# A change to a kernel

A Trainium2 kernel in raw Bass. Each change is traced through the code before it is run; then its result is given, and at the end why.

## The inputs

From the reference program:

~~~python
kernel_name = 'mk_sandwich_d1_jaxref_r4_69f4ca'
~~~

The reference program's inputs, by name, type and shape:

~~~text
L0_attn_x: float32 [32, 512, 256]
L0_attn_Wq: float32 [256, 256]
L0_attn_bq: float32 [256]
L0_attn_Wk: float32 [256, 64]
L0_attn_bk: float32 [64]
L0_attn_Wv: float32 [256, 64]
L0_attn_bv: float32 [64]
L0_attn_Wo: float32 [256, 256]
L0_attn_bo: float32 [256]
L0_ffn_gate_w: float32 [256, 16]
L0_ffn_gate_b: float32 [16]
L0_ffn_shared_wg: float32 [256, 128]
L0_ffn_shared_wu: float32 [256, 128]
L0_ffn_shared_wd: float32 [128, 256]
L0_ffn_experts_wg: float32 [16, 256, 128]
L0_ffn_experts_wu: float32 [16, 256, 128]
L0_ffn_experts_wd: float32 [16, 128, 256]
~~~

## The kernel

This version passes the check below. Parts that the changes do not touch are left out, as marked.

~~~python
from contextlib import ExitStack
import numpy as np
import concourse.bass as bass
from concourse import mybir
F32 = mybir.dt.float32
BF16 = mybir.dt.bfloat16
I32 = mybir.dt.int32
U32 = mybir.dt.uint32
ALU = mybir.AluOpType
ACT = mybir.ActivationFunctionType
AX_X = mybir.AxisListType.X
P = 128
B, T, D = 32, 512, 256
NT = T // P
NC = D // P
H, G, DH = 16, 4, 16
HG = H // G
E, I = 16, 128
# ... lines 19 to 27 left out
SPLIT_AT = EARLY_FINALS = 20
TILES = [(n * T * 2 + E * (P - 1)) // P for n in (SPLIT_AT, B - SPLIT_AT)]
ALL_TILES = sum(TILES)
STRIDE = max(SPLIT_AT, B - SPLIT_AT) * T + P
LIST = E * STRIDE + P
# ... lines 33 to 40 stand in the diff
RSQRT_SEED = float(0x5F3759DF)
MAX_UNITS = [(0, 0, 4, 128, 128), (1, 0, 4, 256, 256), (2, 0, 2, 384, 512), (2, 2, 2, 384, 512),
             (3, 0, 2, 512, 512), (3, 2, 2, 512, 512)]
EXP_UNITS = [(0, h, 1) for h in range(HG)] + [(1, h, 1) for h in range(HG)] + [(2, 0, 2), (2, 2, 2), (3, 0, 4)]
# ... lines 45 to 71 left out
SIDE = {
# ... lines 73 to 105 left out
    "plan_limits": (1, 6),
# ... lines 107 to 120 left out
    order = []
# ... lines 122 to 150 left out
def count_of(steps):
    numbers = {}
    for c in TURNS:
        for _, step, arg, ahead in TURN:
# ... lines 155 to 160 left out
def first_of_tail(steps, numbers):
    return min(numbers[step, arg, c + ahead] for c in (B, B + 1) for _, step, arg, ahead in TURN
               if step in steps and has(step, c + ahead))
D_TAIL = first_of_tail(FOR_DVE, D_NO)
# ... lines 165 to 171 stand in the diff
TAIL_TILES = {(B, 0): [7, 8, 9, 10], (B, 1): list(range(11)), (B, 2): list(range(11)), (B, 3): list(range(11)),
              (B + 1, 0): list(range(11)), (B + 1, 1): list(range(5))}
def tail_tiles():
    slots = [(c, (g, e)) for (c, g), es in TAIL_TILES.items() for e in es]
    return {slot: t for t, slot in enumerate(slots)}
TILE_IN = tail_tiles()
class Pause:
    def __init__(self, eng, cell, zeros=None, done=None):
        self.eng, self.cell, self.zeros, self.done = eng, cell[:, 0:1], zeros, done
    def __call__(self, number=None, later=False):
        if self.done is None:
            self.eng.memset(self.cell, 0.0)
            return
        if later:
            self.eng.wait_ge(self.done, number)
        self.eng.tensor_tensor(self.cell, self.zeros, self.zeros, ALU.add).then_inc(self.done, 1)
class Steps:
    def __init__(self, eng, sem, per):
        self.eng, self.sem, self.per = eng, sem, per
    def begin(self, n):
        self.base, self.c = self.per * n, 0
    def did(self, ins):
        ins.then_inc(self.sem, 1)
        self.c += 1
    def settle(self):
        self.eng.wait_ge(self.sem, self.base + self.c)
# ... lines 198 to 208 left out
def rsqrt_refine(dve, steps, out, work):
    for _ in range(3):
# ... lines 211 to 214 left out
        steps.did(dve.scalar_tensor_tensor(out=out, in0=work[0], scalar=1.5, in1=out, op0=ALU.add, op1=ALU.mult))
# ... lines 216 to 219 left out
def layer(nc, a, out):
    ctx = ExitStack()
    with ctx:
        def sb(name, shape, dt=F32):
            return ctx.enter_context(nc.sbuf_tensor(name, shape, dt))
        def sem(name):
            return ctx.enter_context(nc.semaphore(name))
# ... lines 227 to 231 left out
        sorted_dram = [dram(f"sorted_dram{k}", [LIST, ROW]) for k in range(2)]
        y_dram = dram("y_dram", [2 * TOKENS + ALL_TILES * P, D])
# ... lines 234 to 237 left out
        rope = sb("rope", [P, 4, T])
# ... lines 239 to 242 left out
        wgu = sb("wgu", [P, E + 1, NC, 2 * I])
# ... lines 244 to 248 left out
        before = sb("before", [P, P], BF16)
        ones_bf = sb("ones_bf", [P, P], BF16)
        iota_e = sb("iota_e", [P, E])
# ... lines 252 to 259 stand in the diff
        weights_in = sem("weights_in")
        consts = sem("consts")
        experts_in = sem("experts_in")
# ... lines 263 to 269 stand in the diff
def programs(nc, a, out, v):
    (q_stack_dram, k_stack_dram, h2_dram, sorted_dram) = (
        v[n] for n in ("q_stack_dram", "k_stack_dram", "h2_dram", "sorted_dram"))
    (wq, wkv, bq, bk, rope, wo, bo, gate_w, act_bias, wgu, wd) = (
        v[n] for n in ("wq", "wkv", "bq", "bk", "rope", "wo", "bo", "gate_w", "act_bias", "wgu", "wd"))
    (ident, ident_bf, mask_max, mask_exp, before, ones_bf, iota_e, token) = (
# ... lines 276 to 283 stand in the diff
    with ctx:
        def sb(name, shape, dt=F32):
            return ctx.enter_context(nc.sbuf_tensor(name, shape, dt))
        def psum(name, shape):
            return ctx.enter_context(nc.psum_tensor(name, shape, F32))
        def sem(name):
            return v["keep"].enter_context(nc.semaphore(name))
# ... lines 291 to 316 left out
        h2 = sb("h2", [P, 2, NT, ROW])
# ... lines 318 to 326 left out
        top_at = sb("top_at", [P, NT, 8], U32)
        expert = sb("expert", [P, NT, 2])
# ... lines 329 to 333 left out
        slot = [sb(f"slot{k}", [P, NT, 2], U32) for k in range(2)]
        routed_pos = sb("routed_pos", [P, NT, 2])
        tile_ends, tiles_of, jumps, spare = (sb(n, [P, E]) for n in ("tile_ends", "tiles_of", "jumps", "spare"))
        tiles_i = sb("tiles_i", [P, E], I32)
        past, jumped = sb("past", [P, TQ, E]), sb("jumped", [P, TQ, E])
# ... lines 339 to 371 left out
        plan_steps, planned = sem("plan_steps"), sem("planned")
# ... lines 373 to 376 left out
    block = v["keep"].enter_context(nc.Block())
    @block.sync
    def _(sp):
        tile_turn, rest_of_experts = sync_experts(sp)
        loads = [(wq[:, :, :, :].rearrange("p c o n -> p c (o n)"), a["wq"].rearrange("(c p) n -> p c n", p=P)),
                 (wkv[:, :, :], a["wkv"].rearrange("(c p) n -> p c n", p=P)),
                 (bq[:, :], a["bq"]), (bk[:, :], a["bk"]), (rope[:, :, :], a["rope"])]
# ... lines 384 to 388 left out
        for dst, src in loads:
            sp.dma_start(dst, src).then_inc(weights_in, 16)
        assert len(loads) == N_LOADS
        def load_expert(e):
            if e >= 1:
                sp.wait_ge(doubled, e + 1)
            gate, up, down = (a["eg"][e], a["eu"][e], a["ed"][e]) if e < E else (a["sg"], a["su"], a["sd"])
            sp.dma_start(wgu[:, e, :, 0:I], gate.rearrange("(c p) n -> p c n", p=P)).then_inc(experts_in, 16)
            sp.dma_start(wgu[:, e, :, I:], up.rearrange("(c p) n -> p c n", p=P)).then_inc(experts_in, 16)
            sp.dma_start(wd[:, e, :], down).then_inc(experts_in, 16)
        def store_parts(b, unit):
# ... lines 400 to 404 left out
            for part in range(PARTS):
                if unit < 2:
                    half = slice(unit * DH // 2, (unit + 1) * DH // 2)
                    dst = q_stack_dram[b % 2, Q_BLOCKS[part], half].rearrange("k d h t -> (d h) k t")
# ... lines 409 to 414 left out
                sp.dma_start(dst, src.unsqueeze(1).to_broadcast([src.shape[0], copies, T])) \
# ... lines 416 to 442 left out
        for c in TURNS:
            for at, step, arg, ahead in TURN:
# ... lines 445 to 460 left out
                if at == SIDE["store_q1"] and exists(c + 2):
                    store_parts(c + 2, 1)
                if at == SIDE["store_k"] and exists(c + 2):
# ... lines 464 to 474 stand in the diff
    def _(pool):
        prepare_experts, tile_turn, rest_of_experts = gpsimd_experts(pool)
        pause = Pause(pool, pool_cell, zero_col[0:1, 0:1], paused)
        pool.memset(ident[:, :], 0.0).then_inc(consts, 1)
        pool.memset(ident_bf[:, :], 0.0).then_inc(consts, 1)
        pool.memset(mask_max[:, :], 0.0).then_inc(consts, 1)
        pool.memset(mask_exp[:, :], 0.0).then_inc(consts, 1)
        pool.memset(before[:, :], 0.0).then_inc(consts, 1)
        pool.memset(ones_bf[:, :], 1.0).then_inc(consts, 1)
        pool.memset(zero_col[:, :], 0.0).then_inc(consts, 1)
        pool.memset(counts[:, NT, :], 0.0).then_inc(consts, 1)
        pool.memset(zero_heads[:, :, :], 0.0).then_inc(consts, 1)
        pool.memset(eps[:, :], EPS).then_inc(consts, 1)
        pool.memset(minus_half[:, :], -0.5).then_inc(consts, 1)
        pool.wait_ge(consts, 11)
        for m in (ident, ident_bf):
            pool.affine_select(out=m[:, :], in_=m[:, :], compare_op=ALU.not_equal, fill=1.0, base=0,
                               pattern=[[-1, P]], channel_multiplier=1).then_inc(consts, 1)
        pool.affine_select(out=mask_max[:, :], in_=mask_max[:, :], compare_op=ALU.is_ge, fill=MASKED,
                           base=0, pattern=[[-1, P]], channel_multiplier=1).then_inc(consts, 1)
        pool.affine_select(out=mask_exp[:, :], in_=mask_exp[:, :], compare_op=ALU.is_ge, fill=MASKED,
                           base=0, pattern=[[1, P]], channel_multiplier=-1).then_inc(consts, 1)
        pool.affine_select(out=before[:, :], in_=before[:, :], compare_op=ALU.is_ge, fill=1.0,
                           base=0, pattern=[[-1, P]], channel_multiplier=1).then_inc(consts, 1)
# ... lines 499 to 506 stand in the diff
        pool.iota(token[:, :], pattern=[[P, NT]], base=0, channel_multiplier=1,
                  allow_small_or_imprecise_dtypes=True).then_inc(consts, 1)
        def split(b, unit, stage):
# ... lines 510 to 521 left out
            if stage:
                k = stage - 1
                steps.did(pool.tensor_tensor(parts[k], r, zero_col[0:n, :].to_broadcast([n, T]), ALU.add))
                steps.settle()
                steps.did(pool.tensor_tensor(parts[2] if k == 1 else r, r, parts[k], ALU.subtract))
            elif unit == 0:
                steps.did(pool.tensor_tensor(r, roped_q[:, 0, 0, :], roped_q[:, 1, 1, :], ALU.subtract))
# ... lines 529 to 532 left out
        def split_max(b, pair):
# ... lines 534 to 545 left out
            steps.did(pool.tensor_tensor(negmax_rest[:, :, :], src, parts[0], ALU.subtract))
# ... lines 547 to 549 left out
            steps.did(pool.tensor_tensor(parts[2], negmax_rest[:, :, :], parts[1], ALU.subtract))
            steps.end()
        def root(kind, b, used):
# ... lines 553 to 572 left out
                root_steps_of.settle()
                pool.tensor_tensor(h2_std[:, b, :], var[:, :], out, ALU.mult)
                pool.tensor_tensor(h2_mean[:, b, :], moments[:, kind, :, 0], zero_heads[:, 0, 0:NT], ALU.add)
            root_steps_of.did(pool.tensor_tensor(guess[:, :], moments[:, kind, :, 0], out, ALU.mult))
# ... lines 577 to 590 stand in the diff
                pause(b, b >= 1)
            for k in range(2):
                pool.indirect_dma_start(
                    out=sorted_dram[b // SPLIT_AT][:, :], in_=h2[:, k, j, :], in_offset=None,
                    out_offset=bass.IndirectOffsetOnAxis(ap=slot[b % 2][:, j, k:k + 1], axis=0),
                ).then_inc(scattered[b % 2], 16)
        def divide(b, g):
# ... lines 598 to 601 left out
            pool.tensor_tensor(heads[:, :, g % 2 * DH:(g % 2 + 1) * DH], by_token[:, :, 0:DH],
                               inverse[:, :].unsqueeze(2).to_broadcast([P, T // 32, DH]), ALU.mult) \
                .then_inc(heads_ready, 1)
        root_steps_of = Steps(pool, root_steps, 0)
        root_steps_of.base = root_steps_of.c = 0
        for c in TURNS:
            for at, step, arg, ahead in TURN:
# ... lines 609 to 613 left out
                if step != "side":
                    continue
                if exists(c - 2):
# ... lines 617 to 624 stand in the diff
                    if at == SIDE["root_proj"]:
                        root(LN_PROJ, c - 1, proj_normed)
                    if at == SIDE["root_2"]:
# ... lines 628 to 630 left out
                if exists(c + 2) and c + 2 > 0:
# ... lines 632 to 636 left out
                            split(c + 2, 1, stage)
                    for stage in range(3):
                        if at == SIDE["split2" + "abc"[stage]]:
# ... lines 640 to 646 stand in the diff
    def _(pe):
        tile_turn, rest_of_experts = tensor_experts(pe)
        pe.wait_ge(consts, N_CONSTS)
# ... lines 650 to 691 left out
        def for_dve(step, arg, b):
# ... lines 693 to 696 left out
            if step in ("qe", "kk"):
                if step == "qe" and arg == 0:
                    if b == 0:
                        pe.wait_ge(weights_in, 16 * N_LOADS)
# ... lines 701 to 717 left out
            elif step == "pl":
                part = PLAN_AT.index(b)
                pe.wait_ge(planned, part + 1)
                for w in ((0, 1), (2,))[arg]:
                    for q in range(TQ):
                        at = (w % 2 * TQ + q) * P
                        ins = pe.transpose(ps[:, at:at + P], tile_plan[:, part, w, q:q + 1].to_broadcast([P, P]),
                                           ident[:, :])
            ins.then_inc(d_full, 1)
        def for_act(step, arg, b):
# ... lines 728 to 739 left out
            elif step == "rg":
                pe.wait_ge(doubled, 1)
# ... lines 742 to 760 left out
        for c in TURNS:
            for at, step, arg, ahead in TURN:
                b = c + ahead
                if step == "side" and (c, at) in TILE_IN:
                    tile_turn(TILE_IN[c, at])
# ... lines 766 to 771 left out
                elif step == "P":
                    weigh(b, *arg)
                elif step in FOR_DVE:
# ... lines 775 to 781 stand in the diff
    def _(act):
        tile_turn, rest_of_experts = scalar_experts(act)
        def double_weights(e):
            act.wait_ge(experts_in, 16 * 3 * (e + 1))
            act.activation(wgu[:, e], wgu[:, e], ACT.Copy, scale=2.0).then_inc(doubled, 1)
# ... lines 787 to 824 left out
        def take_v_t(b):
            number = D_NO["kk", 0, b]
            if b == 0:
                act.wait_ge(weights_in, 16 * N_LOADS)
# ... lines 829 to 831 left out
        def normalise(kind, dst, src, b, part, done):
# ... lines 833 to 837 left out
            if part:
                ins.then_inc(done, 1)
        for c in TURNS:
            for at, step, arg, ahead in TURN:
                b = c + ahead
                if step == "side":
                    if c == -3 and at == (3, 10):
                        act.wait_ge(weights_in, 16 * N_LOADS)
                        act.activation(gate_w[:, :, :], gate_w[:, :, :], ACT.Copy, scale=2.0).then_inc(doubled, 1)
# ... lines 847 to 859 left out
                    if (c, at) in TILE_IN:
                        tile_turn(TILE_IN[c, at])
                elif not exists(b):
                    continue
                elif step == "E":
                    exp(b, *arg)
                elif step in FOR_ACT:
# ... lines 867 to 873 stand in the diff
    def _(dve):
        take_plan, split_rows, tile_turn, rest_of_experts = vector_experts(dve)
        pause = Pause(dve, dve_cell)
        dve.memset(ks[KR:P, :, :, :], 1.0).then_inc(stack_ones, 1)
        dve.wait_ge(consts, N_CONSTS)
# ... lines 879 to 899 left out
        def reduce_max(b, g, u):
# ... lines 901 to 907 left out
            dve.tensor_reduce(negmax[:, g // 2, j, at:at + nh], src, AX_X, ALU.max, negate=True) \
                .then_inc(d_taken, 1)
        def take(step, arg, b):
# ... lines 911 to 913 left out
            if step == "qe":
                if arg == 0 and b == 0:
                    dve.wait_ge(weights_in, 16 * N_LOADS)
                if arg == 0 and b >= 1:
                    dve.wait_ge(split_steps, SPLITS * (3 * b - 2) + 1)
                dve.scalar_tensor_tensor(out=roped_q[:, arg, :, :], in0=ps.unsqueeze(1).to_broadcast([P, 2, T]),
                                         scalar=bq[:, arg:arg + 1], in1=rope[:, 0:2, :],
                                         op0=ALU.add, op1=ALU.mult).then_inc(d_taken, 1)
            elif step == "kk":
# ... lines 923 to 925 left out
                for dst, src, k in ((roped_k[:, 0, :], both, 2), (roped_k[even, 1, :], odd, 3)):
                    dve.scalar_tensor_tensor(out=dst, in0=ps[src, :], scalar=bk[src, :], in1=rope[src, k, :],
                                             op0=ALU.add, op1=ALU.mult)
                dve.wait_ge(v_t_ready, b + 1)
                dve.scalar_tensor_tensor(out=roped_k[odd, 1, :], in0=ps[even, :], scalar=bk[even, :],
                                         in1=rope[even, 3, :], op0=ALU.add, op1=ALU.mult).then_inc(d_taken, 1)
            elif step == "op":
                dve.tensor_tensor(proj[:, 2 * arg:2 * arg + 2, :], ps.rearrange("p (j n) -> p j n", j=2),
                                  bo[:, :].unsqueeze(1).to_broadcast([P, 2, D]), ALU.add) \
# ... lines 935 to 963 left out
        def name_choice(b):
# ... lines 965 to 970 left out
            route.did(dve.tensor_copy(expert[:, :, :], top_at[:, :, 0:2]))
            route.did(dve.reciprocal(top_sum[:, :], top_sum[:, :]))
        def weigh_choice(b):
            route.settle()
            for k in range(2):
                route.did(dve.tensor_tensor(h2[:, k, :, D + 1], top[:, :, k], top_sum[:, :], ALU.mult))
                route.did(dve.tensor_scalar(h2[:, k, :, D].bitcast(I32), token[:, :], 2.0, float(k),
                                           ALU.mult, ALU.add))
            for k in range(2):
                route.did(dve.tensor_tensor(onehot[:, :, k, :], iota_e[:, :].unsqueeze(1).to_broadcast([P, NT, E]),
                                           expert[:, :, k].unsqueeze(2).to_broadcast([P, NT, E]),
# ... lines 982 to 985 left out
        def first_split(unit):
# ... lines 987 to 989 left out
            first = Steps(dve, split_steps, 3 * SPLITS)
            first.begin(0)
            first.c = SPLITS * unit
            first.settle()
            if unit == 0:
                dve.wait_ge(d_taken, D_NO["qe", 1, 0] + 1)
                first.did(dve.tensor_tensor(r, roped_q[:, 0, 0, :], roped_q[:, 1, 1, :], ALU.subtract))
            elif unit == 1:
                first.did(dve.tensor_tensor(r, roped_q[:, 0, 1, :], roped_q[:, 1, 0, :], ALU.add))
            else:
                dve.wait_ge(d_taken, D_NO["kk", 0, 0] + 1)
                first.did(dve.tensor_tensor(r, roped_k[:, 0, :], roped_k[:, 1, :], ALU.add))
            for k in range(2):
                first.settle()
                first.did(dve.tensor_copy(parts[k], r))
                first.settle()
                first.did(dve.tensor_tensor(parts[2] if k == 1 else r, r, parts[k], ALU.subtract))
        def count(ps, number, b):
            if b not in (0, SPLIT_AT):
                route.did(dve.tensor_copy(counts[:, 0, :], counts[:, NT, :]))
            else:
                route.did(dve.memset(counts[:, 0, :], 0.0))
            for j in range(NT):
                route.settle()
                route.did(dve.tensor_tensor(counts[:, j + 1, :], counts[:, j, :],
                                           ps[:, (NT + j) * E:(NT + j + 1) * E], ALU.add))
            route.settle()
            dve.tensor_tensor(place[:, :, :], ps[:, 0:NT * E].rearrange("p (j e) -> p j e", j=NT),
                              counts[:, 0:NT, :], ALU.add).then_inc(d_taken, 1)
# ... lines 1019 to 1024 left out
            route.did(dve.tensor_reduce(routed_pos[:, :, :], placed[:, :, :, :], AX_X, ALU.add))
# ... lines 1026 to 1028 left out
            route.did(dve.tensor_scalar(token[:, :], token[:, :], float(T), None, ALU.add))
            route.settle()
            dve.scalar_tensor_tensor(out=slot[b % 2][:, :, :], in0=expert[:, :, :], scalar=float(STRIDE),
# ... lines 1032 to 1034 left out
        plan = Steps(dve, plan_steps, PLAN_STEPS)
        def do(ins):
            plan.did(ins)
            plan.settle()
        def plan_ends(half):
            plan.begin(half)
            do(dve.tensor_scalar(tiles_i[:, :], counts[:, NT, :], float(P - 1), None, ALU.add))
            do(dve.tensor_scalar(tiles_i[:, :], tiles_i[:, :], 7, None, ALU.arith_shift_right))
            do(dve.tensor_copy(tiles_of[:, :], tiles_i[:, :]))
            src, dst = tiles_of, jumps
            for k in (1, 2, 4, 8):
# ... lines 1046 to 1078 stand in the diff
                b = c + ahead
                if step == "side":
                    if c - 2 in (SPLIT_AT - 1, B - 1):
                        if at == SIDE["plan_ends"]:
                            plan_ends((c - 2) // SPLIT_AT)
                        if at == SIDE["plan_tiles"]:
                            plan_tiles((c - 2) // SPLIT_AT)
                        if at == SIDE["plan_limits"]:
                            plan_limits((c - 2) // SPLIT_AT)
# ... lines 1088 to 1120 left out
                    if (c, at) in TILE_IN:
                        tile_turn(TILE_IN[c, at])
# ... lines 1123 to 1130 left out
                elif step in FOR_DVE:
                    take(step, arg, b)
                    if b == 0 and step == "qe" and arg == 1:
                        first_split(0)
# ... lines 1135 to 1147 stand in the diff
    with ctx:
        def sb(name, shape, dt=F32):
            return ctx.enter_context(nc.sbuf_tensor(name, shape, dt))
        def psum(name, shape):
            return ctx.enter_context(nc.psum_tensor(name, shape, F32))
        def sem(name):
            return v["keep"].enter_context(nc.semaphore(name))
        wgu, wd, ident, zero_col, row_no = (v[n] for n in ("wgu", "wd", "ident", "zero_col", "row_no"))
        h2_std, h2_mean, tile_plan = v["h2_std"], v["h2_mean"], v["tile_plan"]
        sorted_dram, y_dram, h2_dram = (v[n] for n in ("sorted_dram", "y_dram", "h2_dram"))
        plan_row = sb("plan_row", [1, 2, 2, TQ * P], I32)
        limits = sb("limits", [P, TQ * P])
        below = sb("below", [P, TQ * P])
        keep = sb("keep", [P, 2, TQ * P], I32)
        aside = sb("aside", [P, 2, TQ * P], I32)
        own_row = sb("own_row", [P, 2, TQ * P])
        rows = sb("rows", [P, RD, ROW])
        rows_t = sb("rows_t", [P, 2, NC, P])
        gate = sb("gate", [P, 2, P])
# ... lines 1167 to 1187 left out
        numbered, kept = sem("numbered"), sem("kept")
# ... lines 1189 to 1209 left out
    def part_of_tile(t):
        return (0, t) if t < TILES[0] else (1, t - TILES[0])
# ... lines 1212 to 1226 left out
    def sync_experts(sp):
        def load_rows(t):
# ... lines 1229 to 1231 left out
                sp.wait_ge(d_taken, D_NO["pl", 0, PLAN_AT[0]] + 1)
            if t == TILES[0]:
                sp.wait_ge(d_taken, D_NO["pl", 0, PLAN_AT[1]] + 1)
# ... lines 1235 to 1242 stand in the diff
                sp.wait_ge(named, t - RD + 1)
            sp.dma_start(rows[:, k, :], sorted_dram[part][bass.ds(at, P), :]).then_inc(rows_loaded[k], 16)
        def load_h2(b):
            if b == 0:
# ... lines 1247 to 1249 left out
                sp.wait_ge(v["gates_exped"], B)
                sp.wait_ge(v["ln_ready"][2], B)
                sp.wait_ge(v["headst_ready"], 2 * B)
                sp.wait_ge(weighed, len(P_NO))
                sp.wait_ge(d_taken, len(D_NO))
                sp.wait_ge(a_taken, len(A_NO))
                sp.wait_ge(kept, 6)
                for i in range(2):
                    sp.wait_ge(v["scattered"][i], 16 * 2 * NT * B // 2)
            if b >= NH:
                sp.wait_ge(x1_back, b - NH + 1)
            sp.dma_start(h2_in[:, b % NH], h2_dram[b].rearrange("(j p) d -> p j d", p=P)) \
                .then_inc(h2_loaded[b % NH], 16)
        def load_y(b):
            if b == 0 or b == SPLIT_AT:
                for k in range(YD):
                    sp.wait_ge(y_stored[k], 16 * stores_of(TILES[0] if b == 0 else ALL_TILES, k))
# ... lines 1267 to 1274 left out
        def turn(t):
            if t == 0:
                for n in range(AHEAD):
                    load_rows(n)
            if t + AHEAD < ALL_TILES:
                load_rows(t + AHEAD)
            if H2_FROM <= t < H2_FROM + 3 * NH and (t - H2_FROM) % 3 == 0:
                load_h2((t - H2_FROM) // 3)
            if Y_FROM <= t < Y_FROM + NY:
                load_y(t - Y_FROM)
            for b, i in final_steps(t):
                if i == 0:
                    if b >= 3:
                        store(b - 3)
                        load_h2(b - 2 + NH - 1)
                if i == 1 and b + NY < EARLY_FINALS:
                    load_y(b + NY)
# ... lines 1292 to 1302 left out
        return turn, rest
    def gpsimd_experts(pool):
        pause = Pause(pool, v["pool_cell"][:, 1:2], zero_col[0:1, 0:1], paused)
        def prepare():
            front_is_free(pool)
            pool.iota(own_row[:, :, :], pattern=[[TILES[0] * P, 2], [P, TQ * P]], base=2 * TOKENS, channel_multiplier=1,
                      allow_small_or_imprecise_dtypes=True).then_inc(numbered, 1)
        def store_y(t):
            k = t % YD
            pool.wait_ge(named, t + 1)
            pool.wait_ge(y_taken, t + 1)
            pause(t, t >= 1)
            pool.indirect_dma_start(
# ... lines 1316 to 1328 stand in the diff
                pool.wait_ge(finished, b - NS + 1)
            pool.tensor_tensor(summed[:, b % NS], y_in[:, b % NY, :, 0, :], y_in[:, b % NY, :, 1, :], ALU.add) \
                .then_inc(pair_added, 1)
        def root(b):
# ... lines 1333 to 1358 left out
            steps.end()
            pool.tensor_tensor(shift[:, b % 2, :], h2_mean[:, b, :], var[:, :], ALU.subtract) \
                .then_inc(norm_ready, 1)
# ... lines 1362 to 1376 stand in the diff
                    root(b - 2)
                if b < B:
                    add_pair(b)
        return prepare, turn, rest
    def tensor_experts(pe):
        expert = {}
# ... lines 1383 to 1387 left out
                ins = pe.transpose(ps_t[:, c * P:(c + 1) * P], rows[:, t % RD, c * P:(c + 1) * P], ident[:, :])
            ins.then_inc(turned, 1)
        def name_expert(t):
# ... lines 1391 to 1397 stand in the diff
                pe.wait_ge(hid_ready, t - 1)
            for c in range(NC):
                ins = pe.matmul(ps_gu[t % 2][:, 0:2 * I], rows_t[:, t % 2, c, :], wgu[:, expert[t], c, :],
# ... lines 1401 to 1407 left out
        def down(t):
# ... lines 1409 to 1411 left out
            pe.matmul(ps_y[t % 2][:, 0:D], hid_t[:, t % 2, :], wd[:, expert[t], :], start=True, stop=True) \
                .then_inc(y_done, 1)
        def s_turn(b):
# ... lines 1415 to 1420 left out
            elif b == EARLY_FINALS:
                pe.wait_ge(turned_out, ALL_TILES)
                pe.wait_ge(hid_t_ready, ALL_TILES)
# ... lines 1424 to 1430 left out
        def s_gates(b):
            pe.wait_ge(s_turned_out, NC * (b + 1))
            if b == EARLY_FINALS:
                pe.wait_ge(hid_ready, ALL_TILES)
            elif b > EARLY_FINALS:
                pe.wait_ge(s_gated, b)
            for c in range(NC):
                ins = pe.matmul(bank_g(b)[:, :], wgu[:, E, c, 0:I], h2t[:, b % 2, c, :],
                                start=(c == 0), stop=(c == NC - 1))
            ins.then_inc(s_gate_done, 1)
        def s_ups(b):
            if b >= 1:
                pe.wait_ge(s_hid_ready, b)
            for c in range(NC):
                ins = pe.matmul(bank_u(b)[:, :], wgu[:, E, c, I:2 * I], h2t[:, b % 2, c, :],
                                start=(c == 0), stop=(c == NC - 1))
            ins.then_inc(s_up_done, 1)
        def s_down(b):
# ... lines 1449 to 1451 left out
            elif b == EARLY_FINALS + 1:
                pe.wait_ge(y_taken, ALL_TILES)
# ... lines 1454 to 1459 left out
        def turn(t):
            if t == 0:
                pe.wait_ge(v["doubled"], E + 2)
                pe.wait_ge(v["experts_in"], 16 * 3 * (E + 1))
                pe.wait_ge(d_taken, D_TAIL)
                pe.wait_ge(a_taken, A_TAIL)
# ... lines 1466 to 1472 stand in the diff
            if t < ALL_TILES:
# ... lines 1474 to 1480 stand in the diff
                    s_turn(b)
                if i == 1:
                    s_gates(b)
                    s_ups(b)
                if i == 2:
                    s_down(b)
# ... lines 1487 to 1497 left out
        return turn, rest
    def scalar_experts(act):
# ... lines 1500 to 1532 left out
                                     bias=shift[:, b % 2, j:j + 1], scale=h2_std[:, b, j:j + 1])
            ins.then_inc(x1_back, 1)
        def turn(t):
# ... lines 1536 to 1542 stand in the diff
            if t < ALL_TILES:
                silu(t)
            for b, i in final_steps(t):
                if i == 0:
                    s_take_turned(b)
                if i == 1:
                    s_silu(b)
                if i == 2 and b >= 1:
                    bring_x1_back(b - 1)
# ... lines 1552 to 1562 left out
        return turn, rest
    def vector_experts(dve):
        pause = Pause(dve, v["dve_cell"][:, 1:2])
        def take_plan(ps, arg, part):
            if arg == 0:
                if part == 0:
                    front_is_free(dve)
                return dve.tensor_copy(plan_row[0:1, part, :, :], ps[0:1, :].rearrange("p (w n) -> p w n", w=2))
            return dve.tensor_copy(limits[:, :], ps[:, 0:TQ * P])
        def split_rows(part):
            done = 3 * part
            dve.wait_ge(d_taken, D_NO["pl", 1, PLAN_AT[part]] + 1)
            dve.tensor_scalar(keep[:, part, :], limits[:, :], row_no[:, 0:1], -1.0, ALU.is_gt, ALU.mult).then_inc(kept, 1)
            dve.tensor_scalar(below[:, :], limits[:, :], row_no[:, 0:1], None, ALU.is_le).then_inc(kept, 1)
            dve.wait_ge(kept, done + 2)
            dve.wait_ge(numbered, 1)
            dve.tensor_tensor(aside[:, part, :], below[:, :], own_row[:, part, :], ALU.mult).then_inc(kept, 1)
            dve.wait_ge(kept, done + 3)
        def multiply(t):
            dve.wait_ge(gated, t + 1)
            if t >= 2:
                dve.wait_ge(hid_turned, t - 1)
            dve.tensor_tensor(hid[:, t % 2, :], ps_gu[t % 2][:, I:2 * I], gate[:, t % 2, :], ALU.mult) \
                .then_inc(hid_ready, 1)
        def name_rows(t):
# ... lines 1588 to 1592 left out
            dve.tensor_tensor(kept_row[:, k:k + 1], rows[:, t % RD, D:D + 1].bitcast(I32),
                              keep[:, part, n:n + 1], ALU.bitwise_and).then_inc(masked, 1)
            dve.wait_ge(masked, t + 1)
            dve.tensor_tensor(to_row[k][:, :], kept_row[:, k:k + 1], aside[:, part, n:n + 1], ALU.bitwise_or) \
# ... lines 1597 to 1610 left out
        def add_shared(b):
            dve.wait_ge(s_done, b + 1)
            dve.wait_ge(pair_added, b + 1)
            for i in range(2):
                halves = slice(2 * i, 2 * i + 2)
                ps = bank_y(b, i)[:, :].rearrange("p (j d) -> p j d", j=2)
                ins = dve.tensor_tensor(summed[:, b % NS, halves], ps, summed[:, b % NS, halves], ALU.add)
# ... lines 1618 to 1630 left out
        def finish(b):
# ... lines 1632 to 1634 left out
            for j in range(NT):
                ins = dve.scalar_tensor_tensor(out=final[:, b % 2, j, :], in0=summed[:, b % NS, j, :],
                                               scalar=rstd[:, b % 2, j:j + 1], in1=x1[:, b % 2, j, :],
                                               op0=ALU.mult, op1=ALU.add)
            ins.then_inc(finished, 1)
# ... lines 1640 to 1646 stand in the diff
                if i == 0 and b >= 2:
                    finish(b - 2)
                if i == 1:
                    s_multiply(b)
                if i == 2:
                    add_shared(b)
                    gather(b)
# ... lines 1654 to 1661 left out
        return take_plan, split_rows, turn, rest
    return sync_experts, gpsimd_experts, tensor_experts, scalar_experts, vector_experts
def kernel(**inputs):
# ... lines 1665 to 1678 left out
    rope = np.stack([cos[nth[:P]] * scale, sin[nth[:P]] * scale, np.tile(cos[k_nth], (2, 1)),
# ... lines 1680 to 1682 left out
    act_bias[:, 1] = np.tile(np.pad(f("ffn_gate_b"), (0, E)), NT)
# ... lines 1684 to 1686 left out
    arrays = {
        "x": f("attn_x"), "wq": f("attn_Wq")[:, q_cols], "wkv": np.concatenate([f("attn_Wk")[:, k_cols], f("attn_Wv")], 1),
        "bq": f("attn_bq")[q_cols].reshape(2, P).T, "bk": np.tile(f("attn_bk")[k_cols], 2).reshape(P, 1),
        "rope": rope, "act_bias": act_bias, "wo": f("attn_Wo")[wo_rows], "bo": f("attn_bo"),
        "gate_w": np.pad(f("ffn_gate_w"), ((0, 0), (0, E))), "eg": f("ffn_experts_wg"), "eu": f("ffn_experts_wu"),
# ... lines 1692 to 1695 left out
    for k in arrays:
        arrays[k] = np.ascontiguousarray(arrays[k])
        ins[k] = nc.dram_tensor(f"in_{k}", arrays[k].shape, F32, kind="ExternalInput").ap()
# ... lines 1699 to 1702 left out
~~~

## The check

Each version is built for the chip and then run in the instruction-level simulator with its race detector on. The run must end, and the outputs must be finite and agree with the reference within bounds. A version can fail by a data race, a semaphore race, a deadlock, NaN or inf, wrong values, a read of memory that it has not written, or a refusal by the build. The simulator fills memory that was never written with NaN and refuses most reads of bytes that still belong to an earlier tile.

## Change 1, to the kernel above

~~~diff
--- before.py
+++ after.py
@@ -33,8 +33,8 @@
 ROW = D + 2
 TQ = 2
 RD, YD = 8, 8
+NAMED = 4
 AHEAD = 5
-PAD_FROM, PAD_EVERY = 70, 6
 H2_FROM = 140
 Y_FROM = TILES[0] + 5
 NH, NY, NS = 6, 3, 3
@@ -165,7 +165,8 @@
 A_TAIL = first_of_tail(FOR_ACT, A_NO)
 SPLITS = 5
 PER_STORE = 16 * 3 * PARTS
-FINALS_FROM, FINALS_OVER = TILES[0] + 8, ALL_TILES - TILES[0] - 10
+LAST_TURN = ALL_TILES + 2 + 12
+FINALS_FROM, FINALS_OVER = TILES[0] + 8, LAST_TURN - TILES[0] - 9
 def final_steps(t):
     n = 3 * EARLY_FINALS
     return [divmod(s, 3) for s in range(n) if FINALS_FROM + s * FINALS_OVER // n == t]
@@ -252,8 +253,7 @@
         token = sb("token", [P, NT])
         h2_std, h2_mean = sb("h2_std", [P, B, NT]), sb("h2_mean", [P, B, NT])
         tile_no, row_no = sb("tile_no", [P, TQ, E]), sb("row_no", [P, 1])
-        pad_base, pad_at = sb("pad_base", [P, E]), sb("pad_at", [P, 2, E], U32)
-        pad_row = wgu[:, E].rearrange("p c n -> p (c n)")[:, 0:ROW]
+        first_rows = rope[:, :, :].rearrange("p k t -> p (k t)")[:, 0:ROW]
         counts = sb("counts", [P, NT + 1, E])
         pool_cell, dve_cell = sb("pool_cell", [1, 2]), sb("dve_cell", [1, 2])
         zero_col = sb("zero_col", [P, 1])
@@ -263,7 +263,7 @@
         h2_stored = sem("h2_stored")
         doubled = sem("doubled")
         scattered = [sem(f"scattered{k}") for k in range(2)]
-        padded, spare_stored = sem("padded"), sem("spare_stored")
+        lists_begun = sem("lists_begun")
         tile_plan = sb("tile_plan", [P, 2, 3, TQ])
         keep = ctx
         programs(nc, a, out, locals())
@@ -276,8 +276,7 @@
         v[n] for n in ("ident", "ident_bf", "mask_max", "mask_exp", "before", "ones_bf", "iota_e", "token"))
     (h2_std, h2_mean, counts, pool_cell, dve_cell, zero_col, tile_no, row_no) = (
         v[n] for n in ("h2_std", "h2_mean", "counts", "pool_cell", "dve_cell", "zero_col", "tile_no", "row_no"))
-    (pad_base, pad_at, pad_row, padded, spare_stored) = (
-        v[n] for n in ("pad_base", "pad_at", "pad_row", "padded", "spare_stored"))
+    first_rows, lists_begun = v["first_rows"], v["lists_begun"]
     (weights_in, experts_in, consts, h2_stored, doubled, scattered, tile_plan) = (
         v[n] for n in ("weights_in", "experts_in", "consts", "h2_stored", "doubled", "scattered", "tile_plan"))
     ctx = ExitStack()
@@ -464,11 +463,13 @@
                     store_parts(c + 2, 2)
                 if (c, at) in TILE_IN:
                     tile_turn(TILE_IN[c, at])
-            if c == E + 1:
-                sp.wait_ge(doubled, E + 2)
+            if c == 0:
+                sp.wait_ge(weights_in, 16 * N_LOADS)
                 for part in range(2):
-                    sp.dma_start(sorted_dram[part][E * STRIDE:LIST, :], pad_row).then_inc(spare_stored, 16)
-        for t in range(len(TILE_IN), ALL_TILES + 2):
+                    sp.dma_start(sorted_dram[part][0:E * STRIDE, :].rearrange("(e s) d -> s e d", e=E)[0:P],
+                                 first_rows.unsqueeze(1).to_broadcast([P, E, ROW])).then_inc(lists_begun, 16)
+                    sp.dma_start(sorted_dram[part][E * STRIDE:LIST, :], first_rows).then_inc(lists_begun, 16)
+        for t in range(len(TILE_IN), LAST_TURN):
             tile_turn(t)
         rest_of_experts()
     @block.gpsimd
@@ -499,8 +500,6 @@
         pool.iota(iota_e[:, :], pattern=[[1, E]], base=0, channel_multiplier=0,
                   allow_small_or_imprecise_dtypes=True).then_inc(consts, 1)
         pool.iota(tile_no[:, :, :], pattern=[[P, TQ], [0, E]], base=0, channel_multiplier=1,
-                  allow_small_or_imprecise_dtypes=True).then_inc(consts, 1)
-        pool.iota(pad_base[:, :], pattern=[[STRIDE, E]], base=0, channel_multiplier=1,
                   allow_small_or_imprecise_dtypes=True).then_inc(consts, 1)
         pool.iota(row_no[:, :], pattern=[[0, 1]], base=0, channel_multiplier=1,
                   allow_small_or_imprecise_dtypes=True).then_inc(consts, 1)
@@ -577,14 +576,9 @@
             root_steps_of.settle()
             pool.tensor_scalar(shift[:, kind, :], guess[:, :], -1.0, None, ALU.mult).then_inc(ln_ready[kind], 1)
             pool.wait_ge(ln_ready[kind], b + 1)
-        def pad(e):
-            if e == 0:
-                pool.wait_ge(planned, 1)
-                pool.wait_ge(spare_stored, 16 * 2)
-            pool.indirect_dma_start(
-                out=sorted_dram[0][:, :], in_=pad_row, in_offset=None,
-                out_offset=bass.IndirectOffsetOnAxis(ap=pad_at[:, 0, e:e + 1], axis=0)).then_inc(padded, 16)
         def scatter(b, j):
+            if b == 0 and j == 0:
+                pool.wait_ge(lists_begun, 16 * 4)
             if j == 0:
                 pool.wait_ge(slots_ready, b + 1)
                 pool.wait_ge(h2_copied, 16 * (b + 1))
@@ -617,8 +611,6 @@
                     for j in range(NT):
                         if at == SIDE[f"scatter{j}"]:
                             scatter(c - 2, j)
-                if SPLIT_AT + 2 <= c < SPLIT_AT + 10 and at in ((0, 2), (2, 0)):
-                    pad(2 * (c - SPLIT_AT - 2) + at[0] // 2)
                 if (c, at) == (B - 1, (2, 5)):
                     prepare_experts()
                 if exists(c - 1):
@@ -640,7 +632,7 @@
                             split(c + 2, 2, stage)
                 if (c, at) in TILE_IN:
                     tile_turn(TILE_IN[c, at])
-        for t in range(len(TILE_IN), ALL_TILES + 2):
+        for t in range(len(TILE_IN), LAST_TURN):
             tile_turn(t)
         rest_of_experts()
     @block.tensor
@@ -775,7 +767,7 @@
                     for_dve(step, arg, b)
                 elif step in FOR_ACT:
                     for_act(step, arg, b)
-        for t in range(len(TILE_IN), ALL_TILES + 2):
+        for t in range(len(TILE_IN), LAST_TURN):
             tile_turn(t)
         rest_of_experts()
     @block.scalar
@@ -867,7 +859,7 @@
                     take(step, arg, b)
                 elif step == "kk":
                     take_v_t(b)
-        for t in range(len(TILE_IN), ALL_TILES + 2):
+        for t in range(len(TILE_IN), LAST_TURN):
             tile_turn(t)
         rest_of_experts()
     @block.vector
@@ -1046,33 +1038,43 @@
                 plan.did(dve.tensor_copy(dst[:, 0:k], src[:, 0:k]))
                 do(dve.tensor_tensor(dst[:, k:E], src[:, k:E], src[:, 0:E - k], ALU.add))
                 src, dst = dst, tile_ends if dst is jumps else jumps
-            do(dve.tensor_tensor(pad_at[:, half, :], counts[:, NT, :], pad_base[:, :], ALU.add))
             do(dve.tensor_tensor(spare[:, :], tile_ends[:, :], tiles_of[:, :], ALU.subtract))
             do(dve.scalar_tensor_tensor(out=spare[:, :], in0=spare[:, :], scalar=float(P),
                                         in1=counts[:, NT, :], op0=ALU.mult, op1=ALU.add))
         def plan_tiles(half):
+            expert_of, first, valid, real, moved = (tile_plan[:, half, 0, :], tile_plan[:, half, 1, :], tile_plan[:, half, 2, :],
+                                                    jumped[:, :, 0], jumped[:, :, 1])
             do(dve.tensor_tensor(past[:, :, :], tile_no[:, :, :],
                                  tile_ends[:, :].unsqueeze(1).to_broadcast([P, TQ, E]), ALU.is_ge))
-            do(dve.tensor_reduce(tile_plan[:, half, 0, :], past[:, :, 0:E - 1], AX_X, ALU.add))
-            do(dve.tensor_scalar(jumps[:, :], tiles_of[:, :], -float(P), float(STRIDE), ALU.mult, ALU.add))
-            do(dve.tensor_tensor(jumped[:, :, :], past[:, :, :],
-                                 jumps[:, :].unsqueeze(1).to_broadcast([P, TQ, E]), ALU.mult))
-            do(dve.tensor_reduce(tile_plan[:, half, 1, :], jumped[:, :, 0:E - 1], AX_X, ALU.add))
-            do(dve.scalar_tensor_tensor(out=tile_plan[:, half, 1, :], in0=tile_no[:, :, 0], scalar=float(P),
-                                        in1=tile_plan[:, half, 1, :], op0=ALU.mult, op1=ALU.add))
-            do(dve.tensor_scalar(jumped[:, :, 0], past[:, :, E - 1], -1.0, 1.0, ALU.mult, ALU.add))
-            do(dve.tensor_tensor(tile_plan[:, half, 1, :], tile_plan[:, half, 1, :], jumped[:, :, 0], ALU.mult))
-            do(dve.scalar_tensor_tensor(out=tile_plan[:, half, 1, :], in0=past[:, :, E - 1], scalar=float(E * STRIDE),
-                                        in1=tile_plan[:, half, 1, :], op0=ALU.mult, op1=ALU.add))
-        def plan_limits(half):
+            do(dve.tensor_reduce(expert_of, past[:, :, 0:E - 1], AX_X, ALU.add))
             do(dve.tensor_tensor(jumps[:, 0:E - 1], spare[:, 1:E], spare[:, 0:E - 1], ALU.subtract))
             do(dve.tensor_tensor(jumped[:, :, 0:E - 1], past[:, :, 0:E - 1],
                                  jumps[:, 0:E - 1].unsqueeze(1).to_broadcast([P, TQ, E - 1]), ALU.mult))
-            do(dve.tensor_reduce(tile_plan[:, half, 2, :], jumped[:, :, 0:E - 1], AX_X, ALU.add))
-            do(dve.scalar_tensor_tensor(out=tile_plan[:, half, 2, :], in0=tile_no[:, :, 0], scalar=-float(P),
-                                        in1=tile_plan[:, half, 2, :], op0=ALU.mult, op1=ALU.add))
-            dve.tensor_scalar(tile_plan[:, half, 2, :], tile_plan[:, half, 2, :], spare[:, 0:1], None, ALU.add) \
-                .then_inc(planned, 1)
+            do(dve.tensor_reduce(valid, jumped[:, :, 0:E - 1], AX_X, ALU.add))
+            do(dve.scalar_tensor_tensor(out=valid, in0=tile_no[:, :, 0], scalar=-float(P), in1=valid,
+                                        op0=ALU.mult, op1=ALU.add))
+            do(dve.tensor_scalar(valid, valid, spare[:, 0:1], None, ALU.add))
+            do(dve.tensor_scalar(jumps[:, :], tiles_of[:, :], float(P), None, ALU.mult))
+            do(dve.tensor_tensor(jumped[:, :, :], past[:, :, :],
+                                 jumps[:, :].unsqueeze(1).to_broadcast([P, TQ, E]), ALU.mult))
+        def plan_limits(half):
+            expert_of, first, valid, real, moved = (tile_plan[:, half, 0, :], tile_plan[:, half, 1, :], tile_plan[:, half, 2, :],
+                                                    jumped[:, :, 0], jumped[:, :, 1])
+            do(dve.tensor_reduce(first, jumped[:, :, 0:E - 1], AX_X, ALU.add))
+            do(dve.scalar_tensor_tensor(out=first, in0=tile_no[:, :, 0], scalar=float(P), in1=first,
+                                        op0=ALU.mult, op1=ALU.subtract))
+            do(dve.tensor_scalar(real, past[:, :, E - 1], -1.0, 1.0, ALU.mult, ALU.add))
+            do(dve.tensor_scalar(moved, valid, -1.0, float(P), ALU.mult, ALU.add))
+            do(dve.tensor_scalar(moved, moved, 0.0, None, ALU.max))
+            do(dve.tensor_tensor(moved, moved, first, ALU.min))
+            do(dve.tensor_tensor(moved, moved, real, ALU.mult))
+            plan.did(dve.tensor_tensor(valid, valid, moved, ALU.add))
+            do(dve.tensor_tensor(first, first, moved, ALU.subtract))
+            do(dve.scalar_tensor_tensor(out=first, in0=expert_of, scalar=float(STRIDE), in1=first,
+                                        op0=ALU.mult, op1=ALU.add))
+            do(dve.tensor_tensor(first, first, real, ALU.mult))
+            dve.scalar_tensor_tensor(out=first, in0=past[:, :, E - 1], scalar=float(E * STRIDE), in1=first,
+                                     op0=ALU.mult, op1=ALU.add).then_inc(planned, 1)
             plan.end()
         for c in TURNS:
             for at, step, arg, ahead in TURN:
@@ -1135,13 +1137,13 @@
                     if b == 0 and step == "kk":
                         first_split(1)
                         first_split(2)
-        for t in range(len(TILE_IN), ALL_TILES + 2):
+        for t in range(len(TILE_IN), LAST_TURN):
             tile_turn(t)
         rest_of_experts()
-PLAN_STEPS = 3 + 8 + 3 + 9 + 4
+PLAN_STEPS = 3 + 8 + 2 + 9 + 11
 ROUTE_STEPS = (1 + NT + NT + 1 + 2 + 4 + 2
                + 1 + NT + 2 + 1 + 1)
-N_CONSTS = 21
+N_CONSTS = 20
 N_LOADS = 9
 def expert_phases(nc, a, out, v):
     ctx = ExitStack()
@@ -1235,8 +1237,6 @@
             if n == 0:
                 for i in range(2):
                     sp.wait_ge(v["scattered"][i], 16 * 2 * NT * (SPLIT_AT, B)[part] // 2)
-                sp.wait_ge(v["padded"], 16 * (part + 1) * E)
-                sp.wait_ge(v["spare_stored"], 16 * 2)
             at = sp.value_load(plan_row[0:1, part, 1, n:n + 1], min_val=0, max_val=LIST - P)
             if t >= RD:
                 sp.wait_ge(y_taken, t - RD + 1)
@@ -1316,13 +1316,6 @@
                 out=y_dram[:, :], in_=ysb[:, k, :], in_offset=None,
                 out_offset=bass.IndirectOffsetOnAxis(ap=to_row[k][:, 0:1].bitcast(U32), axis=0),
             ).then_inc(y_stored[k], 16)
-        def pad(e):
-            if e == 0:
-                pool.wait_ge(v["planned"], 2)
-            pool.indirect_dma_start(
-                out=sorted_dram[1][:, :], in_=v["pad_row"], in_offset=None,
-                out_offset=bass.IndirectOffsetOnAxis(ap=v["pad_at"][:, 1, e:e + 1], axis=0),
-            ).then_inc(v["padded"], 16)
         def add_pair(b):
             pool.wait_ge(y_loaded[b % NY], 16 * (b // NY + 1))
             if b >= NS:
@@ -1362,15 +1355,12 @@
         def turn(t):
             if 3 <= t < ALL_TILES + 3:
                 store_y(t - 3)
-            if t >= PAD_FROM and t < PAD_FROM + PAD_EVERY * E and (t - PAD_FROM) % PAD_EVERY == 0:
-                pad((t - PAD_FROM) // PAD_EVERY)
             for b, i in final_steps(t):
                 if i == 0:
                     add_pair(b)
                 if i == 1 and b >= 1:
                     root(b - 1)
         def rest():
-            turn(ALL_TILES + 2)
             root(EARLY_FINALS - 1)
             for b in range(EARLY_FINALS, B + 2):
                 if b - 2 >= EARLY_FINALS:
@@ -1391,7 +1381,11 @@
             part, n = part_of_tile(t)
             if n == 0:
                 pe.wait_ge(d_taken, D_NO["pl", 0, PLAN_AT[part]] + 1)
-            expert[t] = pe.value_load(plan_row[0:1, part, 0, n:n + 1], min_val=0, max_val=E - 1)
+            if n % NAMED == 0:
+                many = min(NAMED, TILES[part] - n)
+                _, named_now = nc.values_load_multi_w_load_instructions(
+                    plan_row[0:1, part, 0, n:n + many], engines=(mybir.EngineType.PE,), min_val=0, max_val=E - 1)
+                expert.update(zip(range(t, t + many), named_now))
         def gate_up(t):
             pe.wait_ge(turned_out, t + 1)
             if t >= 2:
@@ -1466,7 +1460,7 @@
                 pe.wait_ge(sums_taken, G * B)
                 turn_rows(0)
                 name_expert(0)
-            if t >= 2:
+            if 2 <= t < ALL_TILES + 2:
                 turn_hidden(t - 2)
             if t + 1 < ALL_TILES:
                 turn_rows(t + 1)
@@ -1474,7 +1468,7 @@
                 gate_up(t)
             if t + 1 < ALL_TILES:
                 name_expert(t + 1)
-            if t >= 2:
+            if 2 <= t < ALL_TILES + 2:
                 down(t - 2)
             for b, i in final_steps(t):
                 if i == 0:
@@ -1536,7 +1530,7 @@
             if t == 0:
                 front_is_free(act)
                 take_turned(0)
-            if t >= 2:
+            if 2 <= t < ALL_TILES + 2:
                 take_hidden(t - 2)
             if t + 1 < ALL_TILES:
                 take_turned(t + 1)
@@ -1640,7 +1634,7 @@
         def turn(t):
             if t < ALL_TILES:
                 multiply(t)
-            if t >= 2:
+            if 2 <= t < ALL_TILES + 2:
                 name_rows(t - 2)
                 take_y(t - 2)
             for b, i in final_steps(t):
~~~

### Trace

1. Hunks in order.
- Constants: `NAMED = 4` in, pad constants out.
- `LAST_TURN`, `FINALS_OVER` changed.
- Buffers: `pad_base`, `pad_at`, `pad_row` out; `first_rows` views `rope`.
- Semaphores: `padded`, `spare_stored` out; `lists_begun` in.
- Sync: at the end of `c == 0`, four DMAs fill list heads and the spare tail of `sorted_dram`.
- Pool: one iota out, both `pad` functions out, `scatter(0, 0)` waits on `lists_begun`.
- Tail loops run to `LAST_TURN`.
- Vector: plan arithmetic rewritten; `PLAN_STEPS`, `N_CONSTS` changed.
- `load_rows` loses two waits.
- PE: `name_expert` loads up to four values at once.
- Guards `2 <= t < ALL_TILES + 2` on PE, ACT and DVE; pool `rest` loses `turn(ALL_TILES + 2)`.

2. Tile numbers. TILES[0] = (20480 + 2032)//128 = 175, TILES[1] = (12288 + 2032)//128 = 111, so ALL_TILES = 286 and LAST_TURN = 300. FINALS_FROM = 183 and FINALS_OVER = 300 - 175 - 9 = 116. Step 59 falls at 183 + 59*116//60 = 297, inside the loop ending at 299. All 60 final steps are issued on every engine.

3. Turns past 286. PE's `turn_hidden` and `down` stop at t = 287 by their guard; ACT's `take_hidden` and DVE's `name_rows`/`take_y` likewise. Pool's `3 <= t < ALL_TILES + 3` issues `store_y(285)` at t = 288, now inside the loop, which replaces the removed `turn(ALL_TILES + 2)`. The sync loads keep `t + AHEAD < ALL_TILES`. Counts match.

4. Constants count. One iota with an increment leaves, so 21 becomes 20. Waits on `N_CONSTS` agree.

5. Plan steps. `plan_ends`: 3 + 8 + 2, with `pad_at` gone. `plan_tiles`: past, expert_of, jumps, jumped, reduce, two on valid, jumps, jumped = 9. `plan_limits`: first, first, real, moved, max, min, mult, valid, first, first, first = 11; the last instruction increments `planned` instead. The sum equals `PLAN_STEPS`.

6. Does scratch reuse harm the plan? The doubling loop writes jumps, tile_ends, jumps, tile_ends, so the result ends in `tile_ends` and `jumps` is free. `real` is `jumped[:, :, 0]` and `moved` is `jumped[:, :, 1]`; both are written only after `do(dve.tensor_reduce(first, jumped[:, :, 0:E - 1] ...))` settled. The one `plan.did` without a settle writes `valid`, while the next instruction touches `first` and reads `moved`: disjoint. Same-engine reads otherwise follow a semaphore wait, one of the remedies the Trainium skill's VectorE page lists, since the DRAIN does not protect them.

7. Arithmetic with an expert of 300 rows starting at tile 10. `tiles_of` = 3, `spare` = 10*128 + 300 = 1580. Tile 10: valid 300, first 0, moved max(-172, 0) = 0. Tile 11: valid 172, first 128, moved 0. Tile 12: valid 44, first 256, moved min(84, 256) = 84, so valid = 128 and first = 172. Tile 12 reads list rows 172..299. An unused tile has real = 0, so moved = 0 and first = E*STRIDE = 165888, which is LIST - P. Bounds hold, and all integers are below 2^24.

8. Are all loaded rows written? Full or shifted tiles read only scattered rows. An expert with fewer than 128 rows has first = 0 and reads 0..127, whose heads come from `rearrange("(e s) d -> s e d", e=E)[0:P]`, shape [128, 16, 258] against the broadcast source. Spare rows come from the fourth kind of write, `[E * STRIDE:LIST]`. Both parts are filled. `rope` values are finite, and their column D is masked by `keep` = 0. NaN has no entry here.

9. Ordering of the fill against scatters. Four DMAs add 64; `pool.wait_ge(lists_begun, 16 * 4)` is the full total, so no partial count can satisfy it. Sync issues them at the end of turn 0, pool scatters batch 0 at c = 2; no printed wait in that sync turn needs a scatter. `load_rows` waits on `scattered`, itself downstream of the pool wait. `rope` is loaded under `weights_in` 144, awaited before the source is read, and no printed line writes it later.

10. Removed waits. `spare_stored` and `padded` protected pad rows that no longer exist. `planned` in `pad` guarded `pad_at` only. Nothing else leaned on them in printed lines.

11. `name_expert`. Groups start at n = 0, 4, ..., 172 with many = 3 at the end of part 0; part 1 restarts at n = 0 for t = 175, and ends at n = 108 with 3. `name_expert(t + 1)` runs before `gate_up(t + 1)`, and `down(t - 2)` uses dictionary entries that remain. The source is guarded by the `pl` wait at n = 0. How many PE registers the multi-load keeps is not visible, and no failure can be drawn from it.

12. Where do tile 12's rows go? `keep` is -1 for every row with row_no < 128, so all 128 rows take the destination stored in `rows[:, t % RD, D:D + 1]`. List rows 172..255 also belonged to tile 11 (128..255), with the same destinations. Thus the stores of tiles 11 and 12 both write 84 identical rows of `y_dram`. Previously valid rows were disjoint, and invalid ones went to `own_row`, distinct per tile and partition.

13. Does anything order these two stores? `store_y(t)` waits `named >= t + 1` and `y_taken >= t + 1`, then `pause`, a pool `tensor_tensor` counting `paused`; none of the printed waits is on `y_stored` of the previous tile. Completion goes to `y_stored[t % YD]` with YD = 8, a different semaphore for adjacent tiles; slot reuse concerns tile t - 8. The DMA page of the Trainium skill says two DMAs on one engine or queue are not ordered without a completion-semaphore wait. The writes overlap with nothing between them.

14. Are the bytes equal? Each copy of the row meets the same weights and gate, so values agree and the result would be right in either order. That removes wrong values, not the unordered write pair. Whether the detector resolves indirect rows is the remaining point. In the passing code `spare_stored` writes and scatters through `sorted_dram[:, :]` coexist unordered, so an indirect destination cannot count as the whole tensor; it is either resolved to rows or not tracked. The care to give each invalid row its own destination per tile fits resolved rows.

15. Weighing. Plan arithmetic, fills, counts and turn ranges close. The one fault followed to the end is the overlapping pair of `y_dram` stores, present for nearly every expert with more than 128 rows and an incomplete last tile. It will most likely be reported as a data race; if indirect rows are not tracked, the version would pass with right values.

Verdict before the run: it fails with a data race (chance of passing: 43 in 100).

### Result

The version failed with a data race.

~~~text
RaceCondition: Single-core race (core 0)
WRITE(y_dram) without proper synchronization with prior op WRITE(y_dram) that updates y_stored4 to 112, but this WRITE only waited on y_stored4 >= 96. Both are SDMA packets (numbered per (queue, engine) ring, over the whole run, in the order their producers registered them): prior is packet #308 on SWDGE queue 0 (qPoolDynamic) engine 9; current is packet #309 on SWDGE queue 0 (qPoolDynamic) engine 0: different SDMA engines of one queue, and nothing but a waited semaphore orders packets across engines. Remedy: wait the earlier DMA's semaphore before issuing the later one, or keep every packet o [cut]
Prior Instruction I-11350 :  PL DMACopy out=[dt.float32@y_dram_set:[[256, 69376], [1, 256]]] in=[dt.float32@ysb_set+1024:[[2048, 128], [1, 256]], dt.uint32@to_row4_set:[[1, 128], [1, 1]], R[Pool_last_index_11348]] queue=qPoolDynamic mode=Copy oob_is_err=True cce_op=AluOpType.bypass single_packet=False ant_dge_precooked=False  update:S[y_stored4]+=16
Current Instruction I-11357 :  PL DMACopy out=[dt.float32@y_dram_set:[[256, 69376], [1, 256]]] in=[dt.float32@ysb_set+1280:[[2048, 128], [1, 256]], dt.uint32@to_row5_set:[[1, 128], [1, 1]], R[Pool_last_index_11355]] queue=qPoolDynamic mode=Copy oob_is_err=True cce_op=AluOpType.bypass single_packet=False ant_dge_precooked=False  update:S[y_stored5]+=16
~~~

## Trying a fix

Steps 12 and 13 found this. I-11350 and I-11357 write `y_dram` from adjacent slots 4 and 5; 112 = 16 * 7 is tile 52's full count in `y_stored4`, but tile 53's store follows only 96. `store_y` must wait for the preceding tile. The message is cut in its remedy.

~~~diff
--- before.py
+++ after.py
@@ -1312,4 +1312,6 @@
             pool.wait_ge(named, t + 1)
             pool.wait_ge(y_taken, t + 1)
+            if t >= 1:
+                pool.wait_ge(y_stored[(t - 1) % YD], 16 * ((t - 1) // YD + 1))
             pause(t, t >= 1)
             pool.indirect_dma_start(
~~~

A shifted tile overlaps only the tile before it, since `moved` stays below 128, and the new wait takes that store's full count. It names a DMA the pool has already issued, so it adds no deadlock, and the next increment of that slot is issued after the wait. No count or space changes. The remaining risk is a second fault hidden behind this one, such as in the late turns or in left-out lines. Chance of passing: 86 in 100.

The patched version passed the check.

The run confirms that waiting for the preceding tile's store in `store_y` removes the race and lets the rest of the check pass; it was not run on a chip. The patch cures the fault but orders more than needed: all stores after tile 0 wait, though only a shifted tile repeats rows. It gives up the overlap of neighbouring stores, and the wait also holds back the pool work behind it. The shifted windows stay whole.

## Why change 1 failed

The deciding rule is that two DMAs writing the same bytes have to be ordered, as by a completion semaphore awaited at its full count; sharing a queue is not enough. It comes from the message and from the DMA page of the Trainium skill. Before the change the tiles' valid list rows did not overlap and invalid rows went to `own_row`. By the code both writes carry the same row through the same weights, so a chip would likely end with right values (not run): the checker objects.

The trace in hindsight. The verdict before the run was right. Step 12 decided it by following the shifted tile to duplicated destinations, and step 13 found no `y_stored` wait between neighbours. Recounted, 172 to 255 is 84 rows, `PLAN_STEPS` has 9 and 11, and the tile totals are 175 and 111. Step 8's "the fourth kind of write" is wrong, since the fill has two kinds of DMA, each issued for two parts. Step 10 says that `spare_stored` protected pad rows that no longer exist, but it guarded the tail `[E * STRIDE:LIST]`, which is still written and still read by unused tiles; what now orders those reads is the path of step 9, through `lists_begun` and `scattered`. Step 6's "The one `plan.did` without a settle" holds for `plan_limits` only, since the loop in `plan_ends` has another, which writes `dst[:, 0:k]` beside the disjoint `dst[:, k:E]`. These slips do not bear on the fault. Step 14's doubt, "Whether the detector resolves indirect rows", is settled: it reports this pair although both operands print the whole `y_dram`, while the passing version's equally whole-tensor stores are accepted. Step 11 leaves unseen builder behaviour open; the failing version got past building, and the patched version passed with `name_expert` as changed. Step 14's equal bytes are reasoned from the code; the patched version still writes the duplicated rows, now in order, and its values agree with the reference.

To carry over. When a change shifts a tile's window back over rows an earlier tile handled, follow each duplicated row to its scatter destination; equal values do not order two DMA writes, so mask the duplicates or wait on the earlier store's semaphore.
